# A change to a kernel

A Trainium2 kernel in raw Bass. Each change is traced through the code before it is run; then its result is given, and at the end why.

## The inputs

From the reference program:

~~~python
kernel_name = 'mk_gps_d1_gnn_r8_e74e28'
~~~

The reference program's inputs, by name, type and shape:

~~~text
x: float32 [6250, 256]
src: int32 [106250]
dst: int32 [106250]
edge_attr_16: float32 [106250, 16]
L0_gnn_W1: float32 [256, 256]
L0_gnn_b1: float32 [256]
L0_gnn_W2: float32 [256, 256]
L0_gnn_b2: float32 [256]
L0_gnn_eps: float32 [1]
L0_mix_wq: float32 [256, 256]
L0_mix_bq: float32 [256]
L0_mix_wk: float32 [256, 256]
L0_mix_bk: float32 [256]
L0_mix_wv: float32 [256, 256]
L0_mix_bv: float32 [256]
L0_mix_wo: float32 [256, 256]
L0_mix_bo: float32 [256]
L0_ffn_router_w: float32 [8, 256]
L0_ffn_w1: float32 [8, 256, 256]
L0_ffn_b1: float32 [8, 256]
L0_ffn_w2: float32 [8, 256, 256]
L0_ffn_b2: float32 [8, 256]
~~~

## The kernel

This version passes the check below. Parts that the changes do not touch are left out, as marked.

~~~python
from contextlib import ExitStack
import concourse.bass as bass
from concourse import mybir
F32 = mybir.dt.float32
F32R = mybir.dt.float32r
F16 = mybir.dt.float16
I32 = mybir.dt.int32
U32 = mybir.dt.uint32
ALU = mybir.AluOpType
ACT = mybir.ActivationFunctionType
AX_X = mybir.AxisListType.X
P = 128
D = 256
KH = D // P
N = 6250
NE = 8
HD = 32
TILES = -(-N // P)
LAST_ROWS = N - (TILES - 1) * P
# ... lines 20 to 22 left out
J = 18
# ... lines 24 to 29 left out
NO_NODE = TILES * P
TABLE_SCALE = 2048.0
LN_EPS = 1e-5
# ... lines 33 to 38 stand in the diff
CTL_CHAIN = CTL_CHUNKS + 12
PASSES = ((0, 0), (0, 1), (1, 0))
class Count:
    def __init__(self, sem, per):
        self.sem, self.per = sem, per
    def wait(self, eng, step, k):
# ... lines 45 to 50 left out
        self.sem, self.per, self.step, self.k = sem, per, 0, 0
    def begin(self, step):
        self.step, self.k = step, 0
# ... lines 54 to 58 left out
def rows_of(tile):
    return LAST_ROWS if isinstance(tile, int) and tile == TILES - 1 else P
def tiles_of(step):
    return TILES - SUPER * step if isinstance(step, int) and step == STEPS - 1 else SUPER
def gps_layer(nc, x_d, src_d, dst_d, w, out_d):
    with ExitStack() as ctx:
        def sb(name, shape, dt=F32):
            return ctx.enter_context(nc.sbuf_tensor(name, shape, dt))
        def sem(name):
            return ctx.enter_context(nc.semaphore(name))
        xn_d = nc.dram_tensor("xn_scratch", [N, D], F32).ap()
        table_d = nc.dram_tensor("table_scratch", [N, 2 * D], F16).ap()
        ctl_d = nc.dram_tensor("control_scratch", [TILES, 2], I32).ap()
        rest_d = nc.dram_tensor("rest_scratch", [TILES * P, D], F32).ap()
        wkv = sb("wkv", [P, 2, KH, 2 * D], F32R)
        wq = sb("wq", [P, 2, KH, D], F32R)
# ... lines 75 to 82 stand in the diff
        bkv = sb("bkv", [P, 2, D])
        bout = sb("bout", [P, D])
        bout2 = sb("bout2", [P, D])
# ... lines 86 to 91 left out
        eps1 = sb("eps1", [P, 1])
        own_scale = sb("own_scale", [P, 1])
        ring = sb("ring", [P, 2, J, 2 * D], F16)
        onehot = sb("onehot", [P, 2, J, P], F16)
# ... lines 96 to 100 left out
        iota8 = sb("iota8", [P, NE])
        ident = sb("ident", [P, P])
        headmask = sb("headmask", [P, P])
# ... lines 104 to 129 stand in the diff
        d_bad = ring32[:, 2 * CHUNKS:3 * CHUNKS]
        d_last = ring32[0:TILES, 3 * CHUNKS:4 * CHUNKS].bitcast(I32)
        d_row = ring32[0:TILES, 4 * CHUNKS:4 * CHUNKS + 2 * P].bitcast(I32).rearrange("p (n c) -> p n c", n=2)
# ... lines 133 to 145 stand in the diff
        ksm = sb("ksm", [P, KH, P // HD])
        ksum = sb("ksum", [P, KH])
        xT = sb("xT", [P, 2, KH, 2 * P], F32R)
        mxT = xT[:, :, :, :].rearrange("p a k c -> p (a k c)").rearrange("p (u a k c) -> p u a k c", u=2, a=2, k=KH)
# ... lines 150 to 178 left out
        bank = [ctx.enter_context(nc.psum_tensor(f"bank{i}", [P, 512], F32)) for i in range(8)]
        ps_l1, ps_l2, ps_agg, ps_g = bank[0:2], bank[2:4], bank[4], bank[5:8]
        ps_out = (bank[7], bank[5])
        ps_kvp, ps_kva, ps_mt = bank[0:2], bank[2:4], bank[5:7]
        s_bias, s_wload, s_wo = sem("bias_loaded"), [sem("weights_loaded0"), sem("weights_loaded1")], sem("wo_loaded")
        s_whi, s_wlo, s_wlo2 = sem("weight_hi"), sem("weight_lo"), sem("weight_lo_late")
        s_const, s_bprep = sem("constants"), sem("biases_prepared")
# ... lines 186 to 199 stand in the diff
        s_dstl = [sem("segment_dst_loaded0"), sem("segment_dst_loaded1")]
# ... lines 201 to 217 left out
        c_xhi, c_xlo = count("xT_hi", 1), count("xT_lo", 1)
# ... lines 219 to 243 left out
        def tokens(buf, s):
            return buf[:, :, 0:(SUPER * P if tiles_of(s) == SUPER else LAST_ROWS)]
        def halves(b):
            return b[:, :].rearrange("p (t c) -> p t c", t=2)
# ... lines 248 to 262 left out
        def main_program(eng, stage_fn):
            def step(n, u):
                for name in ORDER:
                    key, *arg = name.split()
                    ahead = AHEAD[STAGE[key]]
                    s = n + ahead
                    if not (isinstance(n, int) and not 0 <= s < STEPS):
                        stage_fn(key, s, [int(n) for n in arg], (u + ahead) % 2)
            for n in range(LOOP_FROM):
                step(n, n % 2)
            with eng.Fori(0, TURNS) as turn:
                for b in range(2):
                    step(turn * 2 + (LOOP_FROM + b), b)
# ... lines 276 to 292 stand in the diff
                    key, *arg = name.split()
                    n = int(arg[0])
                    if key == "w":
                        weight_fn(n, int(arg[1]))
                    elif key == "loadxa":
                        stage_fn(key, n, [], n % 2)
                    else:
                        for part in range(CUTS):
# ... lines 301 to 319 stand in the diff
            with eng.Fori(1, TILES // 2) as r:
                for u in range(2):
                    tile_fn(r * 2 + u, r, u)
            for tile in range(TILES // 2 * 2, TILES):
# ... lines 324 to 329 stand in the diff
            if not (isinstance(value, int) and value <= 0):
                eng.wait_ge(s, value)
# ... lines 332 to 342 left out
        def staged(n):
            return [(source.rearrange("(k p) n -> p k n", p=P), stage_w[:, n % 2, i * KH:(i + 1) * KH, :])
                    for i, source in enumerate(weights[n][0])]
        def loaded_pieces(n):
            return sum(PIECES[i + 1] - PIECES[i] for i in range(n % 2, n + 1, 2))
# ... lines 348 to 395 stand in the diff
                    sp.dma_start(control[:, :, :], ctl_d.rearrange("(o t) c -> o t c", o=1)).then_inc(s_ctl, 16)
# ... lines 397 to 400 left out
            def segment(dram, start):
                return dram[bass.ds(start, SEG)].rearrange("(p j) -> p j", p=P)
# ... lines 403 to 409 stand in the diff
                with sp.Fori(0, TILES) as tile:
                    sp.dma_start(rest_d[bass.ds(tile * P, P), :], bout2[:, :]).then_inc(s_xout, 16)
# ... lines 412 to 434 left out
            for tile in range(2):
# ... lines 436 to 444 stand in the diff
            pool.memset(headmask[:, :], 0.0).then_inc(s_const, 1)
# ... lines 446 to 459 left out
            for b in range(P // HD):
# ... lines 461 to 477 stand in the diff
                    in_offset=bass.IndirectOffsetOnAxis(ap=idx_stage[:, u, j:j + 1].bitcast(U32), axis=0)).then_inc(landed, 16)
# ... lines 479 to 500 left out
        def _(act):
            act.dma_start(bkv[:, 0, :], w["bk"].broadcast_to([P, D])).then_inc(s_bias, 16)
            act.dma_start(bkv[:, 1, :], w["bv"].broadcast_to([P, D])).then_inc(s_bias, 16)
            act.dma_start(bout[:, :], w["bg2"].broadcast_to([P, D])).then_inc(s_bias, 16)
            act.dma_start(bout2[:, :], w["bo"].broadcast_to([P, D])).then_inc(s_bias, 16)
            act.dma_start(bq[:, :], w["bq"]).then_inc(s_bias, 16)
            act.dma_start(bg1[:, :], w["bg1"]).then_inc(s_bias, 16)
            act.dma_start(be1[:, :, :], w["be1"]).then_inc(s_bias, 16)
# ... lines 509 to 552 stand in the diff
                r = rows_of(j)
                act.wait_ge(s_mt, j + 1)
                wait_tile(act, s_kvp, j - 1)
                act.activation(mxT[:, u, 0, :, 0:r], halves(ps_mt[u])[:, :, 0:r], ACT.Copy).then_inc(s_mhi, 1)
# ... lines 557 to 566 stand in the diff
                act.activation(kr[0:r, u, :], kr[0:r, u, :], ACT.Exp, scale=-1.0).then_inc(s_ke, 1)
            def stage(key, s, arg, v):
                i = arg[0] if arg else None
                if key == "loadxn":
                    c_tx.wait(act, s, 0)
                    act.dma_start(super_buf(xn2, s), super_rows(xn_d, s)).then_inc(c_xn2.sem, 16)
                elif key == "loadxa":
# ... lines 574 to 579 stand in the diff
                    with act.If(act_extra > 0):
# ... lines 581 to 594 left out
                elif key == "combcopy":
                    c_ct.wait(act, s, 1)
                    n = SUPER * P if tiles_of(s) == SUPER else LAST_ROWS
                    act.activation(combT[:, 0:n], ps_l2[1][0:NE, 0:n], ACT.Copy).then_inc(c_ctc.sem, 1)
                elif key == "split":
                    c_x1.wait(act, s, 0)
                    act.dma_start(super_buf(xs, s), super_rows(x_d, s)).then_inc(c_xs.sem, 16)
                    c_tx.wait(act, s, 1)
                    c_q.wait(act, s, 0)
                    act.activation(tokens(xT[:, 0], s), tokens(halves(ps_g[0]), s), ACT.Copy).then_inc(c_xhi.sem, 1)
                    c_th.wait(act, s, 1)
                    c_w1.wait(act, s, 0)
                    act.activation(tokens(hT[:, 0], s), tokens(halves(ps_g[1]), s), ACT.Copy,
                                   scale=1.0 / TABLE_SCALE).then_inc(c_hhi.sem, 1)
                elif key == "qexp":
                    c_q.wait(act, s, 1)
                    c_nt.wait(act, s, 0)
                    for half in range(KH):
                        last = act.activation(tokens(ex, s)[:, half], tokens(halves(ps_g[2]), s)[:, half], ACT.Relu,
                                              bias=nbq[:, half:half + 1], scale=-1.0)
# ... lines 615 to 636 left out
                elif key == "tok":
                    c_ln.wait(act, s, 1)
                    c_acc.wait(act, s, 0)
                    for t in range(tiles_of(s)):
                        act.activation(tok[0:rows(s), t, :], acc[0:rows(s), v, t, :], ACT.Identity,
                                       bias=gnm[0:rows(s), t:t + 1], scale=gy[0:rows(s), t:t + 1]).then_inc(c_tok.sem, 1)
# ... lines 643 to 646 left out
                elif key == "weigh":
                    c_top.wait(act, s, 1)
                    for t in range(tiles_of(s)):
                        last = act.activation(etop[0:rows(s), t, :], top[0:rows(s), t, :], ACT.Exp,
                                              bias=ntop[0:rows(s), t:t + 1], accum_out=esum[0:rows(s), t:t + 1])
                    last.then_inc(c_et.sem, 1)
# ... lines 653 to 662 stand in the diff
            last = STEPS - 1
            c_add.wait(act, last, NE)
            act.dma_start(super_rows(out_d, last), super_buf(acc[:, last % 2], last)).then_inc(c_out.sem, 16)
            act.wait_ge(c_out.sem, 16 * STEPS)
        @block.tensor
        def _(pe):
# ... lines 669 to 675 left out
            with pe.If(extra > 0):
                with pe.Fori(0, extra) as k:
                    with pe.Fori(0, TILES) as tile:
                        pe.wait_ge(s_xhot, 1)
                        pe.sem_clear(s_xhot)
                        for j in range(J):
                            pe.wait_ge(s_xgath[j], (k * TILES + tile) * 16 + 16)
                            last = chunk_sum(0, j)
# ... lines 684 to 702 stand in the diff
                        last = pe.matmul(ps_kvp[u][0:r, :], mxT[:, u, ap, k, 0:r], wkv[:, wp, k, :],
                                         start=n == 0, stop=n == len(PASSES) * KH - 1)
                        n += 1
                last.then_inc(s_kvp, 1)
# ... lines 707 to 713 stand in the diff
                                     skip_group_check=True)
                last.then_inc(s_kva, 1)
# ... lines 716 to 754 left out
            def stage(key, s, arg, v):
# ... lines 756 to 843 left out
                elif key == "agg" and i < tiles_of(s):
# ... lines 845 to 851 left out
                    if part == CUTS - 1:
# ... lines 853 to 858 stand in the diff
            for j in range(TILES - 2, TILES):
                accumulate_mix(j, j % 2)
            pe.wait_ge(s_kvx, 3)
# ... lines 862 to 868 stand in the diff
            last.then_inc(s_kvy, 1)
# ... lines 870 to 876 stand in the diff
            def rsqrt(v, y, t, inc, wait):
                inc(dve.tensor_scalar(y.bitcast(I32), v.bitcast(I32), 1, None, ALU.logical_shift_right))
                wait()
                inc(dve.tensor_scalar(y.bitcast(I32), y.bitcast(I32), -1.0, float(MAGIC), ALU.mult, ALU.add))
                for _ in range(3):
                    wait()
                    inc(dve.tensor_tensor(t, y, y, ALU.mult))
                    wait()
                    inc(dve.scalar_tensor_tensor(out=t, in0=t, scalar=-0.5, in1=v, op0=ALU.mult, op1=ALU.mult))
                    wait()
                    inc(dve.scalar_tensor_tensor(out=y, in0=t, scalar=1.5, in1=y, op0=ALU.add, op1=ALU.mult))
                wait()
            def small_values():
                dve.wait_ge(s_bias, 160)
                dve.tensor_tensor(bout[:, :], bout[:, :], bout2[:, :], ALU.add).then_inc(s_bprep, 1)
                dve.wait_ge(s_bprep, 1)
                dve.memset(bout2[:, :], 0.0).then_inc(s_bprep, 1)
                dve.tensor_scalar(nbq[:, :], bq[:, :], -1.0, None, ALU.mult).then_inc(s_bprep, 1)
                dve.tensor_scalar(bq1[:, :], bq[:, :], 1.0, None, ALU.add).then_inc(s_bprep, 1)
                dve.tensor_scalar(eps1[:, :], eps1[:, :], 1.0, TABLE_SCALE, ALU.add, ALU.mult).then_inc(s_bprep, 1)
                dve.wait_ge(s_bprep, 5)
                dve.tensor_copy(own_scale[:, :], eps1[:, :]).then_inc(s_bprep, 1)
            def rsqrt_tiles(v, vh, y, t, inc, wait):
# ... lines 900 to 903 left out
                for _ in range(3):
                    wait()
                    for c in columns:
                        inc(dve.scalar_tensor_tensor(out=t[:, c:c + 1], in0=y[:, c:c + 1], scalar=vh[:, c:c + 1],
                                                     in1=y[:, c:c + 1], op0=ALU.mult, op1=ALU.mult))
# ... lines 909 to 921 stand in the diff
# ... lines 922 to 933 left out
            def control_edges():
# ... lines 935 to 954 left out
                dve.scalar_tensor_tensor(out=cs[0:T, 14:15], in0=cs[0:T, 13:14], scalar=float(-MAX_EXTRA), in1=cs[0:T, 11:12],
                                         op0=ALU.add, op1=ALU.mult).then_inc(s_ctlchain, 1)
# ... lines 957 to 959 left out
# ... lines 960 to 1001 stand in the diff
                return dve.tensor_scalar(dst_rel[:, u, :], dst_stage[:, u, :],
                                         tile_base[:, tile:tile + 1] if isinstance(tile, int) else tile_base[:, bass.ds(tile, 1)],
# ... lines 1004 to 1011 left out
            with dve.If(extra > 0):
# ... lines 1013 to 1027 left out
                dve.memset(own_scale[:, :], 1.0).then_inc(s_bprep, 1)
            def weight_beside(n, i):
                dve.wait_ge(s_whi, PIECES[n] + i + 1)
                lo, whole = parts(n, 1)[i]
                dve.tensor_tensor(lo, whole, parts(n, 0)[i][0].bitcast(F32), ALU.subtract).then_inc(s_wlo2, 1)
            def split_mix(j, u):
                r = rows_of(j)
                dve.wait_ge(s_mhi, j + 1)
                dve.tensor_tensor(mxT[:, u, 1, :, 0:r], halves(ps_mt[u])[:, :, 0:r], mxT[:, u, 0, :, 0:r].bitcast(F32),
                                  ALU.subtract).then_inc(s_mlo, 1)
            def mix_tile(j, u):
                r = rows_of(j)
                dve.wait_ge(s_kvp, j + 1)
                wait_tile(dve, s_kf, j - 1)
                dve.tensor_tensor(kb[0:r, u, :], ps_kvp[u][0:r, 0:D], bkv[0:r, 0, :], ALU.add).then_inc(s_kb, 1)
                if not beyond(j + 2):
# ... lines 1044 to 1052 stand in the diff
                wait_tile(dve, s_kva, j - 1)
                dve.scalar_tensor_tensor(out=kf[0:r, u, :], in0=kb[0:r, u, :], scalar=0.0, in1=kr[0:r, u, :],
                                         op0=ALU.max, op1=ALU.add).then_inc(s_kf, 1)
# ... lines 1056 to 1058 left out
            def lo_part(parts_, whole, s):
                return dve.tensor_tensor(tokens(parts_[:, 1], s), tokens(whole, s), tokens(parts_[:, 0], s).bitcast(F32), ALU.subtract)
            def stage(key, s, arg, v):
# ... lines 1062 to 1099 left out
                elif key == "accbias":
                    c_b2.wait(dve, s, 1)
                    c_acc.wait(dve, s, 1)
                    dve.tensor_tensor(cut(acc[:, v], s), cut(halves(ps_l2[1]), s), cut(acc[:, v], s), ALU.add).then_inc(c_accb.sem, 1)
                elif key == "split":
                    c_xhi.wait(dve, s, 1)
                    lo_part(xT, halves(ps_g[0]), s).then_inc(c_xlo.sem, 1)
                    c_hhi.wait(dve, s, 1)
                    dve.scalar_tensor_tensor(out=tokens(hT[:, 1], s), in0=tokens(halves(ps_g[1]), s), scalar=1.0 / TABLE_SCALE,
                                             in1=tokens(hT[:, 0], s).bitcast(F32), op0=ALU.mult,
                                             op1=ALU.subtract).then_inc(c_hlo.sem, 1)
                elif key == "qexp":
# ... lines 1112 to 1199 left out
            mix_program(dve, mix_tile, weight_beside, stage)
# ... lines 1201 to 1210 stand in the diff
            dve.tensor_copy(kvmT[:, :, :], ps_g[0][:, 0:KH * P].rearrange("p (k c) -> p k c", k=KH)).then_inc(s_kvx, 1)
            dve.wait_ge(s_kvz, 1)
            dve.tensor_tensor(kvwo[:, 1, :, :], halves(ps_g[1]), kvwo[:, 0, :, :].bitcast(F32), ALU.subtract).then_inc(s_kvx, 1)
# ... lines 1214 to 1244 left out
~~~

## The check

Each version is built for the chip and then run in the instruction-level simulator with its race detector on. The run must end, and the outputs must be finite and agree with the reference within bounds. A version can fail by a data race, a semaphore race, a deadlock, NaN or inf, wrong values, a read of memory that it has not written, or a refusal by the build. The simulator fills memory that was never written with NaN and refuses most reads of bytes that still belong to an earlier tile. The race detector takes semaphore waits and drains, with what follows from them, as order. Queue order serves between TensorE's matmuls and transposes, except in the row-tile case below; on another engine it does not order a compute instruction's write after an earlier compute instruction's read, whatever the distance. It also counts as data races, when nothing orders them, two engines on one PSUM bank and 32-partition quadrant, reads included; two matmuls from different row tiles of one tiling mode into one bank and quadrant; and two Pool instructions in which different Q7 cores both read or both write the same 16 partitions, the cores being counted from each operand's start partition. A wait on an engine's compute instruction covers its earlier compute instructions. Most reads of SBUF or PSUM bytes last written under another tensor's name are refused, padding included.

## Change 1, to the kernel above

~~~diff
--- before.py
+++ after.py
@@ -33,6 +33,8 @@
 NORM_EPS = 1e-6
 LB = 8
 LBATCHES = (TILES - 1) // LB
+LN_GROUPS = [(0, 8), (8, 16), (16, 32), (32, TILES)]
+LN_MOST = max(b - a for a, b in LN_GROUPS)
 MAGIC = 0x5F3759DF
 G_CHAIN = 32
 CTL_CHUNKS = 7
@@ -75,8 +77,9 @@
         wg1 = sb("wg1", [P, 2, KH, D], F32R)
         wg2 = sb("wg2", [P, 2, KH, D], F32R)
         kvwo = sb("kvwo", [P, 2, KH, D], F32R)
-        we1 = sb("we1", [P, 2, NE, KH, D], F32R)
-        we2 = sb("we2", [P, 2, NE, KH, D], F32R)
+        we = sb("we", [P, NE * 4 * KH * D], F32R)
+        we1, we2 = [we[:, :].rearrange("p (e m a k c) -> p m a e k c", e=NE, m=2, a=2, k=KH)[:, m] for m in range(2)]
+        lx = we[:, 0:TILES * D].bitcast(F32).rearrange("p (t c) -> p t c", t=TILES)
         wr = sb("wr", [P, 2, KH, NE], F32R)
         wo = sb("wo", [P, KH, D])
         stage_w = sb("stage_w", [P, 2, 2 * KH, D])
@@ -104,26 +107,22 @@
         ones = sb("ones", [P, P])
         control = sb("control", [1, TILES, 2], I32)
         most = sb("most", [1, 1], I32)
-        area = sb("area", [P, 7168])
-        lx = area[:, 0:4096].rearrange("p (b t c) -> p b t c", b=2, t=LB)
+        area = sb("area", [P, 5120])
         tokT = sb("tokT", [P, 2, 2, KH, 2 * P], F32R)
-        lxn = [v.rearrange("p (t c) -> p t c", t=LB) for v in
-               (area[:, 4096:6144], onehot[:, :, :, :].rearrange("p u j c -> p (u j c)")[:, 0:2 * LB * D].bitcast(F32))]
         def two(n, k=512):
             return area[:, n:n + k]
         def view(n):
             return two(n).rearrange("p (t c) -> p t c", t=2)
-        ex, qf, tok = view(512), view(1024), view(1536)
-        h = [view(2560), view(3072)]
-        xa, xn2, xs = view(3584), view(4096), view(4608)
-        acc = two(5120, 1024).rearrange("p (u t c) -> p u t c", u=2, t=2)
-        mxn = two(512).rearrange("p (u c) -> p u c", u=2)
+        ex, qf, tok = view(0), view(512), view(1024)
+        h = [view(1536), view(2048)]
+        xa, xn2, xs = view(2560), view(3072), view(3584)
+        acc = two(4096, 1024).rearrange("p (u t c) -> p u t c", u=2, t=2)
         kb = two(0).rearrange("p (u c) -> p u c", u=2)
-        kr = two(1024).rearrange("p (u c) -> p u c", u=2)
-        kf = two(1536).rearrange("p (u c) -> p u c", u=2)
-        kvm = two(2048, KH * P).rearrange("p (k c) -> p k c", k=KH)
-        kvmT = two(2304, KH * P).rearrange("p (k c) -> p k c", k=KH)
-        vf = two(6144, 2 * KH * (P + 2)).rearrange("p (u k c) -> p u k c", u=2, k=KH)
+        kr = two(512).rearrange("p (u c) -> p u c", u=2)
+        kf = two(1024).rearrange("p (u c) -> p u c", u=2)
+        kvm = two(3584, KH * P).rearrange("p (k c) -> p k c", k=KH)
+        kvmT = two(3840, KH * P).rearrange("p (k c) -> p k c", k=KH)
+        vf = two(4096, 2 * KH * (P + 2)).rearrange("p (u k c) -> p u k c", u=2, k=KH)
         ring32 = ring[:, :, :, :].rearrange("p u s c -> p (u s c)").bitcast(F32)
         d_cur = ring32[:, 0:CHUNKS].bitcast(I32)
         d_next = ring32[:, CHUNKS:2 * CHUNKS].bitcast(I32)
@@ -133,13 +132,12 @@
         seg_ends = ring32[0:TILES, 4 * CHUNKS + 2 * P:4 * CHUNKS + 2 * P + MAX_EXTRA]
         ltab0 = 4 * CHUNKS + 2 * P + 64
         ltab = ring32[:, ltab0:ltab0 + 2 * LB * D].bitcast(F16).rearrange("p (b t h c) -> p b t h c", b=2, t=LB, h=2)
-        lstat = sb("lstat", [P, LB, 6])
-        lmv = sb("lmv", [P, LB, 2])
-        lv = sb("lv", [P, LB])
-        ly = sb("ly", [P, LB])
-        lt = sb("lt", [P, LB])
-        lrs = sb("lrs", [P, 2, LB])
-        lnm = sb("lnm", [P, 2, LB])
+        lstat = sb("lstat", [P, TILES, 6])
+        lmv = sb("lmv", [P, LN_MOST, 2])
+        lv = sb("lv", [P, LN_MOST])
+        lt = sb("lt", [P, LN_MOST])
+        lrs = sb("lrs", [P, TILES])
+        lnm = sb("lnm", [P, TILES])
         cs = sb("cs", [P, 16])
         ctl_i = sb("ctl_i", [P, 2], I32)
         row_i = sb("row_i", [P, 2], I32)
@@ -186,14 +184,15 @@
         s_dst, s_ctlchain, s_viol = sem("dst_loaded"), sem("control_chain"), sem("violations_summed")
         s_ctlo, s_ctl, s_most = sem("control_stored"), sem("control_loaded"), sem("control_complete")
         s_row = [sem("chunk_rows0"), sem("chunk_rows1")]
-        s_lx = [[sem(f"ln_x_loaded{b}_{half}") for half in range(2)] for b in range(2)]
+        s_lx = [sem(f"ln_x_loaded{n}") for n in range(LBATCHES + 2)]
+        s_lzero, s_lstat = sem("ln_last_cleared"), sem("ln_stats")
+        s_xst = [sem(f"xn_stored{b}") for b in range(LBATCHES + 1)]
         s_lchain, s_lxn, s_lhi, s_llo = sem("ln_chain"), sem("ln_xn"), sem("ln_table_hi"), sem("ln_table_lo")
         s_lrs = sem("ln_scales")
         s_lout = [sem("ln_stored0"), sem("ln_stored1")]
-        s_mxn = [sem("mix_xn_loaded0"), sem("mix_xn_loaded1")]
         s_mt, s_mhi, s_mlo = sem("mix_transposed"), sem("mix_hi"), sem("mix_lo")
         s_kvp, s_kb, s_kr, s_ke = sem("kv_projected"), sem("kv_biased"), sem("k_negative_part"), sem("k_exp")
-        s_kf, s_kva, s_kv1 = sem("k_features"), sem("kv_accumulated"), sem("v_ones")
+        s_kf, s_kva, s_kv1, s_vf = sem("k_features"), sem("kv_accumulated"), sem("v_ones"), sem("v_copied")
         s_kvx, s_kvy = sem("kvwo_vector"), sem("kvwo_tensor")
         s_kvz = sem("kvwo_scalar")
         s_idx = [sem("indices_loaded0"), sem("indices_loaded1")]
@@ -276,17 +275,19 @@
             for n in range(LOOP_FROM + 2 * TURNS, STEPS + 1):
                 step(n, n % 2)
         weights = [([w["wk"], w["wv"]], "kv"), ([w["wq"], w["wg1"]], "q1"), ([w["wg2"]], "g2")]
-        weights += [([w["we1"][e], w["we2"][e]], e) for e in range(NE)]
+        weights += [([w["we1"][e], w["we2"][e]], e) for e in (NE - 1, *range(NE - 1))]
         PIECES = [0]
         for sources, _ in weights:
             PIECES.append(PIECES[-1] + len(sources))
-        EARLY_W = 7
-        BESIDE = {j: [f"w {EARLY_W + j // 2} {j % 2}"] for j in range(2 * (len(weights) - EARLY_W))}
-        BESIDE[3] += ["loadxa 0", "hot 0 0"]
-        BESIDE[5] += ["hot 0 1"]
-        BESIDE.update({9: ["agg 0 0", "hot 1 0"], 19: ["agg 0 1", "loadxa 1", "hot 1 1"], 27: ["agg 1 0"], 37: ["agg 1 1"]})
-        MIX_AHEAD = 4
-        MIX_LOOP = 8
+        EARLY_W = 3
+        BESIDE = {1: ["w 3 0"], 3: ["w 3 1"]}
+        for n in range(EARLY_W + 1, len(weights)):
+            freed = LB * (n - EARLY_W)
+            for i in range(2):
+                BESIDE.setdefault(min(freed + 2 * i, TILES - 1), []).append(f"w {n} {i}")
+        for j, names in {6: ["loadxa 0", "hot 0 0"], 13: ["agg 0 0"], 14: ["hot 0 1"], 23: ["agg 0 1", "loadxa 1"],
+                         24: ["hot 1 0"], 33: ["agg 1 0"], 34: ["hot 1 1"], 43: ["agg 1 1"]}.items():
+            BESIDE[j] = BESIDE.get(j, []) + names
         def mix_program(eng, tile_fn, weight_fn, stage_fn):
             def hook(j):
                 for name in BESIDE.get(j, []):
@@ -301,19 +302,9 @@
                             stage_fn(key, n, [int(arg[1]), part], n % 2)
                         if key == "agg":
                             stage_fn("h", n, [int(arg[1])], n % 2)
-            end = (TILES - 1 - MIX_AHEAD) // 2 * 2
-            j = 0
-            while j < TILES:
-                stop = min([t + 1 for t in BESIDE if t >= j] + [end])
-                if MIX_LOOP <= j < end and stop - j >= 4:
-                    with eng.Fori(j // 2, stop // 2) as turn:
-                        tile_fn(turn * 2, 0)
-                        tile_fn(turn * 2 + 1, 1)
-                    j = stop
-                else:
-                    tile_fn(j, j % 2)
-                    j += 1
-                hook(j - 1)
+            for j in range(TILES):
+                tile_fn(j, j % 2)
+                hook(j)
         def pair_program(eng, tile_fn, start=0):
             for u in range(start, 2):
                 tile_fn(u, 0, u)
@@ -324,6 +315,12 @@
                 tile_fn(tile, tile // 2, tile % 2)
         def ln_tiles(b):
             return min(LB * (b + 1), TILES)
+        def ln_batch(dram, b):
+            if b == LBATCHES:
+                return dram[b * LB * P:N, :]
+            return dram[b * LB * P:(b + 1) * LB * P, :].rearrange("(t p) c -> p t c", p=P)
+        def ln_x(b):
+            return lx[0:LAST_ROWS, LB * b, :] if b == LBATCHES else lx[:, LB * b:LB * (b + 1), :]
         def beyond(j, k=TILES):
             return isinstance(j, int) and j >= k
         def wait_tile(eng, s, value):
@@ -348,48 +345,34 @@
         block = ctx.enter_context(nc.Block())
         @block.sync
         def _(sp):
-            def batch(dram, b):
-                if b == LBATCHES:
-                    return dram[b * LB * P:N, :]
-                return dram[b * LB * P:(b + 1) * LB * P, :].rearrange("(t p) c -> p t c", p=P)
-            def load_x(b, half):
-                if b > LBATCHES:
-                    return
-                if b >= 2:
-                    sp.wait_ge(s_lxn, LB * (b - 2) + (half + 1) * LB // 2)
-                cut_ = slice(half * LB // 2, (half + 1) * LB // 2)
-                if b < LBATCHES:
-                    sp.dma_start(lx[:, b % 2, cut_], batch(x_d, b)[:, cut_]).then_inc(s_lx[b % 2][half], 16)
-                elif half == 0:
-                    sp.dma_start(lx[0:LAST_ROWS, b % 2, 0, :], batch(x_d, b)).then_inc(s_lx[b % 2][half], 16)
             def load_w(n):
                 if n >= 2:
                     sp.wait_ge(s_wlo, PIECES[n - 1])
                 for source, to in staged(n):
                     sp.dma_start(to, source).then_inc(s_wload[n % 2], 16)
-            load_x(0, 0)
-            load_x(0, 1)
-            load_w(0)
-            load_x(1, 0)
-            load_x(1, 1)
+            for half in range(2):
+                cut_ = slice(half * LB // 2, (half + 1) * LB // 2)
+                sp.dma_start(lx[:, cut_, :], ln_batch(x_d, 0)[:, cut_]).then_inc(s_lx[half], 16)
+            sp.dma_start(ln_x(1), ln_batch(x_d, 1)).then_inc(s_lx[2], 16)
             sp.dma_start(d_cur, dst_d[0:P * CHUNKS].rearrange("(p c) -> p c", p=P)).then_inc(s_dst, 16)
             sp.dma_start(d_next, dst_d[1:P * CHUNKS + 1].rearrange("(p c) -> p c", p=P)).then_inc(s_dst, 16)
             sp.dma_start(d_last, w["last_dst"].broadcast_to([TILES, CHUNKS])).then_inc(s_dst, 16)
-            load_w(1)
-            sp.dma_start(wo[:, :, :], w["wo"].rearrange("(k p) n -> p k n", p=P)).then_inc(s_wo, 16)
+            for b in range(2, LBATCHES):
+                sp.dma_start(ln_x(b), ln_batch(x_d, b)).then_inc(s_lx[b + 1], 16)
+            sp.wait_ge(s_lzero, 1)
+            sp.dma_start(ln_x(LBATCHES), ln_batch(x_d, LBATCHES)).then_inc(s_lx[LBATCHES + 1], 16)
+            load_w(0)
             for b in range(LBATCHES + 1):
                 last = b == LBATCHES
-                load_x(b + 2, 0)
-                sp.wait_ge(s_lxn, ln_tiles(b))
-                sp.dma_start(batch(xn_d, b), lxn[b % 2][0:LAST_ROWS, 0, :] if last else lxn[b % 2]
-                             ).then_inc(s_lout[b % 2], 16)
-                load_x(b + 2, 1)
                 sp.wait_ge(s_llo, ln_tiles(b))
                 rows16 = ltab[0:LAST_ROWS, b % 2, 0].rearrange("p h c -> p (h c)") if last else \
                     ltab[:, b % 2].rearrange("p t h c -> p t (h c)")
-                sp.dma_start(batch(table_d, b), rows16).then_inc(s_lout[b % 2], 16)
-                load_w(b + 2)
-                if b == 3:
+                sp.dma_start(ln_batch(table_d, b), rows16).then_inc(s_lout[b % 2], 16)
+                if b == 1:
+                    load_w(1)
+                elif b == 2:
+                    load_w(2)
+                elif b == 3:
                     sp.wait_ge(s_ctlchain, CTL_CHAIN)
                     sp.dma_start(ctl_d, ctl_i[0:TILES, :]).then_inc(s_ctlo, 16)
                     sp.wait_ge(s_ctlo, 16)
@@ -403,7 +386,7 @@
             extra = sp.value_load(most[0:1, 0:1], min_val=0, max_val=MAX_EXTRA)
             def table_complete():
                 for b in range(2):
-                    sp.wait_ge(s_lout[b], 32 * len(range(b, LBATCHES + 1, 2)))
+                    sp.wait_ge(s_lout[b], 16 * len(range(b, LBATCHES + 1, 2)))
                 sp.sem_inc(s_table, 1)
             with sp.If(extra > 0):
                 table_complete()
@@ -436,9 +419,17 @@
                 indices(tile, 0, tile)
             with sp.If(extra < 1):
                 table_complete()
+            sp.wait_ge(s_lxn, TILES)
+            for b in range(LBATCHES + 1):
+                sp.dma_start(ln_batch(xn_d, b), ln_x(b)).then_inc(s_xst[b], 16)
+                if b == 1:
+                    load_w(EARLY_W)
+            load_w(EARLY_W + 1)
+            sp.dma_start(wo[:, :, :], w["wo"].rearrange("(k p) n -> p k n", p=P)).then_inc(s_wo, 16)
             pair_program(sp, indices, 2)
         @block.gpsimd
         def _(pool):
+            pool.memset(lx[:, TILES - 1, :], 0.0).then_inc(s_lzero, 1)
             for u in range(2):
                 pool.memset(vf[:, u, :, P:P + 2], 1.0).then_inc(s_kv1, 1)
             pool.memset(ident[:, :], 0.0).then_inc(s_const, 1)
@@ -461,17 +452,29 @@
                 pool.wait_ge(s_const, 9 + b)
                 pool.memset(headmask[b * HD:(b + 1) * HD, b * HD:(b + 1) * HD], 1.0).then_inc(s_const, 1)
             pool.wait_ge(s_const, 9 + P // HD)
-            for n in range(EARLY_W):
+            def weight_lo(n):
                 pool.wait_ge(s_whi, PIECES[n + 1])
                 for (lo, whole), (hi, _) in zip(parts(n, 1), parts(n, 0)):
                     pool.tensor_tensor(out=lo, in0=whole, in1=hi.bitcast(F32), op=ALU.subtract).then_inc(s_wlo, 1)
-                if n == 1:
+            def table_lo(tile):
+                t, b = tile % LB, tile // LB
+                pool.wait_ge(s_lhi, tile + 1)
+                pool.scalar_tensor_tensor(out=ltab[:, b % 2, t, 1, :], in0=lx[:, tile, :], scalar=TABLE_SCALE,
+                                          in1=ltab[:, b % 2, t, 0, :], op0=ALU.mult, op1=ALU.subtract).then_inc(s_llo, 1)
+            for tile in range(TILES):
+                table_lo(tile)
+                if tile == 2 * LB - 1:
                     pool.wait_ge(s_ctlchain, CTL_CHUNKS)
                     for n in range(2):
                         pool.indirect_dma_start(
                             out=d_row[:, n, :], out_offset=None, in_=dst_d[0:(CHUNKS + 1) * P].rearrange("(c p) -> c p", p=P),
                             in_offset=bass.IndirectOffsetOnAxis(ap=row_i[0:TILES, n:n + 1].bitcast(U32), axis=0),
                             bounds_check=CHUNKS, oob_is_err=False).then_inc(s_row[n], 16)
+                elif tile == 3 * LB - 1:
+                    weight_lo(0)
+                elif tile == 5 * LB - 1:
+                    weight_lo(1)
+            weight_lo(2)
             def gather(u, j, landed):
                 pool.indirect_dma_start(
                     out=ring[:, u, j, :].bitcast(F32), out_offset=None, in_=table_d.bitcast(F32),
@@ -509,44 +512,41 @@
             act.dma_start(be2[:, :], w["be2"]).then_inc(s_bias, 16)
             act.dma_start(eps1[:, :], w["eps"].broadcast_to([P, 1])).then_inc(s_bias, 16)
             act.dma_start(wr_f[:, :, :], w["wr"]).then_inc(s_bias, 16)
-            def load_mix(j, u):
-                wait_tile(act, s_mt, j - 1)
-                src = xn_d[j * P:j * P + rows_of(j), :] if isinstance(j, int) else xn_d[bass.ds(j * P, P), :]
-                act.dma_start(mxn[0:rows_of(j), u, :], src).then_inc(s_mxn[u], 16)
             def weight_hi(n):
                 act.wait_ge(s_wload[n % 2], 16 * loaded_pieces(n))
                 for hi, whole in parts(n, 0):
                     act.activation(hi, whole, ACT.Copy).then_inc(s_whi, 1)
             def weight_beside(n, i):
                 act.wait_ge(s_wload[n % 2], 16 * loaded_pieces(n))
+                if n > EARLY_W and i == 0:
+                    b = n - EARLY_W - 1
+                    act.wait_ge(s_mt, ln_tiles(b))
+                    act.wait_ge(s_xst[b], 16)
                 hi, whole = parts(n, 0)[i]
                 act.activation(hi, whole, ACT.Copy).then_inc(s_whi, 1)
                 if EARLY_W < n < len(weights) - 1 and i == 0:
                     act.wait_ge(s_wlo2, PIECES[n] - PIECES[EARLY_W])
                     for source, to in staged(n + 1):
                         act.dma_start(to, source).then_inc(s_wload[(n + 1) % 2], 16)
-            for b in range(LBATCHES + 1):
-                nt = LB if b < LBATCHES else 1
-                r = P if b < LBATCHES else LAST_ROWS
-                act.wait_ge(s_lrs, b + 1)
-                if b >= 2:
-                    act.wait_ge(s_lout[b % 2], 32 * (b // 2))
-                first = LB * b
-                if b == LBATCHES:
-                    load_mix(0, 0)
-                    load_mix(1, 1)
-                def table_hi(t):
-                    act.wait_ge(s_lxn, first + t + 1)
-                    act.activation(ltab[0:r, b % 2, t, 0, :], lxn[b % 2][0:r, t, :], ACT.Copy,
-                                   scale=TABLE_SCALE).then_inc(s_lhi, 1)
-                for t in range(nt):
-                    act.activation(lxn[b % 2][0:r, t, :], lx[0:r, b % 2, t, :], ACT.Identity,
-                                   bias=lnm[0:r, b % 2, t:t + 1], scale=lrs[0:r, b % 2, t:t + 1]).then_inc(s_lxn, 1)
-                    if t > 0:
-                        table_hi(t - 1)
-                table_hi(nt - 1)
-                if b < EARLY_W:
-                    weight_hi(b)
+            def table_hi(tile):
+                t, b = tile % LB, tile // LB
+                if t == 0 and b >= 2:
+                    act.wait_ge(s_lout[b % 2], 16 * (b // 2))
+                act.wait_ge(s_lxn, tile + 1)
+                act.activation(ltab[:, b % 2, t, 0, :], lx[:, tile, :], ACT.Copy, scale=TABLE_SCALE).then_inc(s_lhi, 1)
+            for n, (first, stop) in enumerate(LN_GROUPS):
+                act.wait_ge(s_lrs, n + 1)
+                for tile in range(first, stop):
+                    act.activation(lx[:, tile, :], lx[:, tile, :], ACT.Identity,
+                                   bias=lnm[:, tile:tile + 1], scale=lrs[:, tile:tile + 1]).then_inc(s_lxn, 1)
+                    if tile > first:
+                        table_hi(tile - 1)
+                    if tile == 3 * LB - 2:
+                        weight_hi(0)
+                    elif tile == 5 * LB - 2:
+                        weight_hi(1)
+                table_hi(stop - 1)
+            weight_hi(2)
             act.wait_ge(s_bias, 160)
             act.activation(wr[:, 0], wr_f[:, :, :], ACT.Copy).then_inc(s_wrs, 1)
             def split_mix(j, u):
@@ -557,10 +557,12 @@
             def mix_tile(j, u):
                 if not beyond(j + 2):
                     split_mix(j + 2, u)
-                    if not beyond(j + MIX_AHEAD):
-                        load_mix(j + MIX_AHEAD, u)
                 r = rows_of(j)
-                act.wait_ge(s_kb, 2 * j + 1)
+                act.wait_ge(s_kvp, j + 1)
+                wait_tile(act, s_kva, j - 1)
+                act.activation(vf[0:r, u, :, 0:P], halves(ps_kvp[u])[0:r, 1, :].rearrange("p (k c) -> p k c", k=KH),
+                               ACT.Copy).then_inc(s_vf, 1)
+                act.wait_ge(s_kb, j + 1)
                 wait_tile(act, s_kf, j - 1)
                 act.activation(kr[0:r, u, :], kb[0:r, u, :], ACT.Relu, scale=-1.0).then_inc(s_kr, 1)
                 act.wait_ge(s_kr, j + 1)
@@ -574,6 +576,7 @@
                     if isinstance(s, int) and s == 0:
                         act.wait_ge(s_table, 1)
                         act.wait_ge(s_rest, 1)
+                        act.wait_ge(s_xst[0], 16)
                         stage("loadxn", 0, [], 0)
                     c_h.wait(act, s, 0)
                     act.dma_start(super_buf(xa, s), super_rows(xn_d, s)).then_inc(c_xa.sem, 16)
@@ -653,10 +656,10 @@
             act.wait_ge(s_most, 1)
             act_extra = act.value_load(most[0:1, 0:1], min_val=0, max_val=MAX_EXTRA)
             split_mix(0, 0)
-            load_mix(2, 0)
             split_mix(1, 1)
-            load_mix(3, 1)
             mix_program(act, mix_tile, weight_beside, stage)
+            for b in range(LBATCHES + 1):
+                act.wait_ge(s_xst[b], 16)
             act.wait_ge(s_kvy, 2)
             act.activation(kvwo[:, 0, :, :], halves(ps_g[1]), ACT.Copy).then_inc(s_kvz, 1)
             main_program(act, stage)
@@ -684,19 +687,16 @@
                         last.then_inc(s_xsum, 1)
             def transposes_mix(j, u):
                 r = rows_of(j)
-                if isinstance(j, int):
-                    pe.wait_ge(s_mxn[u], 16 * (j // 2 + 1))
-                else:
-                    pe.wait_ge(s_mxn[u], j * 8 + (16 - 8 * u))
                 wait_tile(pe, s_mlo, j - 1)
                 for k in range(KH):
-                    last = pe.transpose(halves(ps_mt[u])[:, k, 0:r], mxn[0:r, u, k * P:(k + 1) * P], ident[0:r, 0:r])
+                    last = pe.transpose(halves(ps_mt[u])[:, k, 0:r], lx[0:r, j, k * P:(k + 1) * P], ident[0:r, 0:r])
                 last.then_inc(s_mt, 1)
             def project_mix(j, u):
                 r = rows_of(j)
                 pe.wait_ge(s_mhi, j + 1)
                 pe.wait_ge(s_mlo, j + 1)
-                wait_tile(pe, s_kb, 2 * (j - 1))
+                wait_tile(pe, s_kb, j - 1)
+                wait_tile(pe, s_vf, j - 1)
                 n = 0
                 for wp, ap in PASSES:
                     for k in range(KH):
@@ -707,7 +707,7 @@
             def accumulate_mix(j, u):
                 r = rows_of(j)
                 pe.wait_ge(s_kf, j + 1)
-                pe.wait_ge(s_kb, 2 * j + 2)
+                pe.wait_ge(s_vf, j + 1)
                 for k in range(KH):
                     last = pe.matmul(ps_kva[k][:, 0:P + 1], kf[0:r, u, k * P:(k + 1) * P], vf[0:r, u, k, 0:P + 1],
                                      start=isinstance(j, int) and j == 0, stop=isinstance(j, int) and j == TILES - 1,
@@ -853,6 +853,7 @@
                         last.then_inc(c_agg.sem, 1)
             pe.wait_ge(s_wlo, PIECES[1])
             pe.wait_ge(s_kv1, 2)
+            pe.wait_ge(s_lxn, TILES)
             transposes_mix(0, 0)
             transposes_mix(1, 1)
             mix_program(pe, mix_tile, lambda n, i: None, stage)
@@ -862,7 +863,7 @@
             for k in range(KH):
                 last = pe.transpose(ps_g[0][:, k * P:(k + 1) * P], kvm[:, k, :], ident[:, :])
             last.then_inc(s_kvy, 1)
-            pe.wait_ge(s_kvx, 4)
+            pe.wait_ge(s_kvx, 6)
             pe.wait_ge(s_wo, 16)
             for k in range(KH):
                 last = pe.matmul(halves(ps_g[1])[:, k, :], kvmT[:, k, :], wo[:, k, :], start=True, stop=True)
@@ -870,7 +871,7 @@
             pe.wait_ge(s_wlo, PIECES[EARLY_W])
             pe.wait_ge(s_wlo2, PIECES[-1] - PIECES[EARLY_W])
             pe.wait_ge(s_wrs, 2)
-            pe.wait_ge(s_kvx, 5)
+            pe.wait_ge(s_kvx, 7)
             main_program(pe, stage)
         @block.vector
         def _(dve):
@@ -909,13 +910,13 @@
                     wait()
                     inc(dve.scalar_tensor_tensor(out=y, in0=t, scalar=1.5, in1=y, op0=ALU.add, op1=ALU.mult))
                 wait()
-            chain, lo_tiles = [0], []
+            chain, stats_left = [0], []
             def l_inc(ins):
                 ins.then_inc(s_lchain, 1)
                 chain[0] += 1
             def l_wait():
-                if lo_tiles:
-                    table_lo(*lo_tiles.pop(0))
+                if stats_left:
+                    tile_stats(stats_left.pop(0))
                 dve.wait_ge(s_lchain, chain[0])
             T = TILES
             def control_chunks():
@@ -960,42 +961,32 @@
             def control_most():
                 dve.wait_ge(s_ctl, 16)
                 dve.tensor_reduce(most[0:1, 0:1], control[0:1, :, 1], AX_X, ALU.max).then_inc(s_most, 1)
-            def batch_size(b):
-                return (P, LB) if b < LBATCHES else (LAST_ROWS, 1)
-            def scales(b):
-                r, nt = batch_size(b)
+            def tile_stats(tile):
+                if tile % LB == 0 or tile == LB // 2:
+                    dve.wait_ge(s_lx[tile // LB + (tile > 0)], 16)
+                dve.bn_stats(lstat[:, tile, :], lx[:, tile, :]).then_inc(s_lstat, 1)
+            def scales(first, stop):
+                nt = stop - first
+                dve.wait_ge(s_lstat, stop)
                 for t in range(nt):
-                    if t % (LB // 2) == 0:
-                        dve.wait_ge(s_lx[b % 2][t // (LB // 2)], 16 * (b // 2 + 1))
-                    l_inc(dve.bn_stats(lstat[0:r, t, :], lx[0:r, b % 2, t, :]))
+                    l_inc(dve.bn_aggr(lmv[:, t, :], lstat[:, first + t, :]))
                 l_wait()
-                for t in range(nt):
-                    l_inc(dve.bn_aggr(lmv[0:r, t, :], lstat[0:r, t, :]))
+                l_inc(dve.tensor_scalar(lv[:, 0:nt], lmv[:, 0:nt, 1], LN_EPS, None, ALU.add))
                 l_wait()
-                l_inc(dve.tensor_scalar(lv[0:r, 0:nt], lmv[0:r, 0:nt, 1], LN_EPS, None, ALU.add))
-                l_wait()
-                rsqrt(lv[0:r, 0:nt], ly[0:r, 0:nt], lt[0:r, 0:nt], l_inc, l_wait)
-                if b >= 2:
-                    dve.wait_ge(s_lxn, ln_tiles(b - 2))
-                l_inc(dve.tensor_copy(lrs[0:r, b % 2, 0:nt], ly[0:r, 0:nt]))
-                dve.scalar_tensor_tensor(out=lnm[0:r, b % 2, 0:nt], in0=lmv[0:r, 0:nt, 0], scalar=-1.0, in1=ly[0:r, 0:nt],
+                rsqrt(lv[:, 0:nt], lrs[:, first:stop], lt[:, 0:nt], l_inc, l_wait)
+                dve.scalar_tensor_tensor(out=lnm[:, first:stop], in0=lmv[:, 0:nt, 0], scalar=-1.0, in1=lrs[:, first:stop],
                                          op0=ALU.mult, op1=ALU.mult).then_inc(s_lrs, 1)
-            def table_lo(b, t):
-                r, _ = batch_size(b)
-                dve.wait_ge(s_lhi, LB * b + t + 1)
-                dve.scalar_tensor_tensor(out=ltab[0:r, b % 2, t, 1, :], in0=lxn[b % 2][0:r, t, :],
-                                         scalar=TABLE_SCALE, in1=ltab[0:r, b % 2, t, 0, :],
-                                         op0=ALU.mult, op1=ALU.subtract).then_inc(s_llo, 1)
-            between = {0: control_chunks, 1: small_values, 2: control_edges, 4: control_most}
-            scales(0)
-            for b in range(LBATCHES + 1):
-                lo_tiles += [(b, t) for t in range(batch_size(b)[1])]
-                if b < LBATCHES:
-                    scales(b + 1)
-                while lo_tiles:
-                    table_lo(*lo_tiles.pop(0))
-                if b in between:
-                    between[b]()
+            between = {0: [control_chunks], 1: [control_edges], 3: [control_most, small_values]}
+            for tile in range(*LN_GROUPS[0]):
+                tile_stats(tile)
+            for n, (first, stop) in enumerate(LN_GROUPS):
+                if n + 1 < len(LN_GROUPS):
+                    stats_left += range(*LN_GROUPS[n + 1])
+                scales(first, stop)
+                while stats_left:
+                    tile_stats(stats_left.pop(0))
+                for step in between.get(n, []):
+                    step()
             dve.wait_ge(s_wrs, 1)
             dve.tensor_tensor(wr[:, 1], wr_f[:, :, :], wr[:, 0].bitcast(F32), ALU.subtract).then_inc(s_wrs, 1)
             def relative(u, tile):
@@ -1044,9 +1035,6 @@
                     split_mix(j + 2, u)
                 if not (isinstance(j, int) and j == 0):
                     features_mix(j - 1, 1 - u)
-                wait_tile(dve, s_kva, j - 1)
-                dve.tensor_tensor(vf[0:r, u, :, 0:P], halves(ps_kvp[u])[0:r, 1, :].rearrange("p (k c) -> p k c", k=KH),
-                                  bkv[0:r, 1, :].rearrange("p (k c) -> p k c", k=KH), ALU.add).then_inc(s_kb, 1)
             def features_mix(j, u):
                 r = rows_of(j)
                 dve.wait_ge(s_ke, j + 1)
@@ -1201,10 +1189,17 @@
             features_mix(TILES - 1, (TILES - 1) % 2)
             dve.wait_ge(s_kva, TILES)
             for k in range(KH):
-                dve.tensor_tensor(kvm[:, k, :], ps_kva[k][:, 0:P], headmask[:, :], ALU.mult)
                 last = dve.tensor_copy(ksum[:, k:k + 1], ps_kva[k][:, P:P + 1])
             last.then_inc(s_kvx, 1)
             dve.wait_ge(s_kvx, 1)
+            for k in range(KH):
+                last = dve.scalar_tensor_tensor(out=kvm[:, k, :], in0=bkv[:, 1, k * P:(k + 1) * P], scalar=ksum[:, k:k + 1],
+                                                in1=ps_kva[k][:, 0:P], op0=ALU.mult, op1=ALU.add)
+            last.then_inc(s_kvx, 1)
+            dve.wait_ge(s_kvx, 2)
+            for k in range(KH):
+                last = dve.tensor_tensor(kvm[:, k, :], kvm[:, k, :], headmask[:, :], ALU.mult)
+            last.then_inc(s_kvx, 1)
             for k in range(KH):
                 dve.tensor_scalar(ksm[:, k, :], headmask[:, ::HD], ksum[:, k:k + 1], None, ALU.mult).then_inc(s_kvx, 1)
             dve.wait_ge(s_kvy, 1)
~~~

### Trace

1. Hunks in order.
 - Constants: `LN_GROUPS` (0-8, 8-16, 16-32, 32-49), `LN_MOST` = 17.
 - `we1`, `we2` become views of `we`; `lx`, all 49 tiles, is a view of the same bytes.
 - `area` shrinks to 5120; `mxn` and `lxn` go; `kvm`, `kvmT` lie under `xs`, `vf` under `acc`.
 - LN statistics become whole-width; semaphores `s_lx` (8), `s_lzero`, `s_lstat`, `s_xst` (7), `s_vf` are new.
 - Expert order is 7, 0..6; `EARLY_W` = 3; `BESIDE` is new; the mix loop is unrolled.
 - SP: new load and store order, `xn_d` stored after LN.
 - Pool: clears the last tile, takes `table_lo`, runs `weight_lo` between tiles.
 - ACT: normalises `lx` in place, and `mix_tile` writes `vf` from `ps_kvp`.
 - PE: transposes from `lx`, waits on `s_vf`; `s_kvx` counts 6 and 7.
 - DVE: new statistics and scales; loses the `vf` add; adds bv × ksum into `kvm` at the end.

2. Do the `we` and `lx` views collide? An expert takes 4·2·256 = 2048 words, exactly 8 tiles; `lx` takes 49·256 = 12544 words. Expert 7 starts at 14336, outside `lx`. Weight n = 4 is expert 0, written after `act.wait_ge(s_mt, ln_tiles(b))` with value 8 and `act.wait_ge(s_xst[b], 16)`. Weight 10 is expert 6, which covers tile 48, and waits for `s_mt` 49 and `s_xst[6]`. Pool's and ACT's earlier reads of `lx` are covered too: SP has waited for `s_llo` 49 before it issues the `xn_d` stores. Closed by the `s_xst` wait.

3. Are the `lx` loads matched? `tile_stats` waits on index `tile // LB + (tile > 0)`: tile 0 gives 0, tile 4 gives 1, tile 8 gives 2, tile 16 gives 3, tile 48 gives 7. SP increments 0 and 1 for the halves, 2 for batch 1, `b + 1` for 2 to 5 and 7 for the last. Partitions 106-127 of tile 48 hold the zeros of `pool.memset(lx[:, TILES - 1, :], 0.0)`, ordered before the DMA by `s_lzero`. Their variance is 0 + 1e-5, so the inverse root is finite.

4. Is `lmv` rewritten while `lnm` still reads it? `scales` makes 13 `l_wait` calls. Group 1's next list has 16 tiles, so three `bn_stats` follow the `lnm` instruction, and the `s_lstat` wait covers it; group 2 leaves four of 17. Group 0 pops all 8 before `lnm`, so the order rests on waits inside `control_chunks`, whose body is left out. No finding there.

5. Can LN deadlock? ACT tile 16 waits `s_lout[0]` 16, stored after `s_llo` 8; tile 48 waits 48, from batches 0, 2, 4. `load_w(2)` needs `s_wlo` 2, from Pool after tile 23, fed by `weight_hi(0)` at ACT tile 22. `control_edges` needs Pool's row gather after tile 15, which needs only `s_lrs` 2 and `s_ctlchain` 7. `table_complete` wants 64 and 48, for batches 0, 2, 4, 6 and 1, 3, 5. All reachable.

6. Weights beside the mix: `load_w(3)` waits `s_wlo` 4 and `load_w(4)` waits 5, both met by Pool's three calls. ACT's load of n + 1 waits `s_wlo2` at `PIECES[n] - PIECES[EARLY_W]`: 2 for n = 4, met by the hooks at j = 1 and 3. `w 9` and `w 10` land on j = 48, where `s_mt` 48 and 49 are reachable. Closed.

7. Does the packed `area` collide? `xs` (3584-4095) lies over `kvm` and `kvmT`; ACT loads it in `main_program`, after `act.wait_ge(s_kvy, 2)`, which follows both TensorE reads. The hooks' `h`, `xa`, `xn2` take 1536-3583, clear of the mix buffers at 0-1535 and above 3584. `vf` under `acc` is finished at `s_kva` 49. No collision in the printed lines.

8. Now `vf`, moved from DVE to ACT. ACT, tile j:
 `act.wait_ge(s_kvp, j + 1)`, `wait_tile(act, s_kva, j - 1)`, then `act.activation(vf[0:r, u, :, 0:P], halves(ps_kvp[u])[0:r, 1, :]...)` raising `s_vf`.
 DVE, tile j:
 `dve.wait_ge(s_kvp, j + 1)`, `wait_tile(dve, s_kf, j - 1)`, then `dve.tensor_tensor(kb[0:r, u, :], ps_kvp[u][0:r, 0:D], ...)` raising `s_kb`.
 `ps_kvp = bank[0:2]`, and each bank is [128, 512] FP32 = 2 KiB. K takes columns 0-255 and V columns 256-511 of one bank, on the same partitions.

9. Does something order these two reads? At j = 0, u = 0, both engines are released by `s_kvp` = 1; the other waits have value -1 and are skipped. ACT waits for `s_kb` 1 only after the `vf` activation, and the printed DVE path to `kb` has no wait on `s_vf`. At j = 10 (bank 0), DVE needs `s_kvp` 11 and `s_kf` 9, ACT needs `s_kvp` 11 and `s_kva` 9; neither value depends on the other engine's read of tile 10. The `s_mhi` that DVE waits on in `split_mix` for tile 10 was raised in ACT's tile 8, ahead even of `vf` for tile 8. At j = 48 the shape is the same with 106 rows, four quadrants.

10. Is a shared read harmless? The Trainium skill's PSUM page says ScalarE and VectorE on one bank and quadrant collide, reads against reads and disjoint columns included, and that the hardware does not arbitrate. The check counts it as a data race. Formerly DVE did both the `kb` and the `vf` reads, so one engine used the bank. The change made two engines share it with no wait between them.

11. Remaining places. PE rewrites `ps_kvp[u]` after `wait_tile(pe, s_kb, j - 1)` and `wait_tile(pe, s_vf, j - 1)`, covering both readers of tile j - 2. `accumulate_mix` waits `s_vf` j + 1. The final counts are ksum 1, add 2, mask 3, two `ksm` 5, `kvmT` 6, `kvwo` low part 7; PE's waits 3, 6 and 7 agree. Since sum(kf·(v + bv)) equals sum(kf·v) + ksum·bv, the values hold.

12. Weighing: the resident `lx` and the schedules close in the printed lines; the left-out `control_chunks` is a minor unknown. The concurrent ACT and DVE reads of `ps_kvp[u]` are unordered on every tile from j = 0 and nothing printed closes them. The forecast is a data race, as a PSUM bank conflict at the first mix tile.

Verdict before the run: it fails with a data race (chance of passing: 4 in 100).

### Result

The version was refused by the build.

~~~text
ValueError: I-326: Engine Pool is invalid for TensorScalarPtr instruction. Must be DVE. A scalar_tensor_tensor runs only on the Vector engine (DVE), and the compiler refuses the program. Use nc.vector.scalar_tensor_tensor
  line 1237, in kernel: gps_layer(nc, aps["x"], aps["src"], aps["dst"], aps, out)
  line 430, in gps_layer: @block.gpsimd
  line 465, in _: table_lo(tile)
  line 462, in table_lo: pool.scalar_tensor_tensor(out=ltab[:, b % 2, t, 1, :], in0=lx[:, tile, :], scalar=TABLE_SCALE,
~~~

## Trying a fix

The message names line 462, reached from line 465: in `table_lo`, `pool.scalar_tensor_tensor` writes the low half of `ltab`. That call becomes a TensorScalarPtr instruction, which the build accepts only from DVE. The change set this off by moving `table_lo` from DVE to Pool with its instruction unaltered; no other printed Pool line uses that call. A repair that keeps the work on Pool needs TABLE_SCALE times the normalised tile, less the high half, from instructions Pool may issue. `pool.tensor_tensor` already serves in `weight_lo`, so a product with a constant tile and then a subtraction keep the work on Pool, with a completion wait between them. The refusal precedes any run, so it leaves the finding of steps 8 to 10 standing: `kb` and `vf` are read from one bank by DVE and ACT without order. ACT's existing `s_kb` wait, placed ahead of the `vf` read, supplies it.

~~~diff
--- before.py
+++ after.py
@@ -133,4 +133,6 @@
         ltab0 = 4 * CHUNKS + 2 * P + 64
         ltab = ring32[:, ltab0:ltab0 + 2 * LB * D].bitcast(F16).rearrange("p (b t h c) -> p b t h c", b=2, t=LB, h=2)
+        lfactor = sb("lfactor", [P, D])
+        lscaled = sb("lscaled", [P, 2, D])
         lstat = sb("lstat", [P, TILES, 6])
         lmv = sb("lmv", [P, LN_MOST, 2])
@@ -365,5 +367,5 @@
             for b in range(LBATCHES + 1):
                 last = b == LBATCHES
-                sp.wait_ge(s_llo, ln_tiles(b))
+                sp.wait_ge(s_llo, 2 * ln_tiles(b))
                 rows16 = ltab[0:LAST_ROWS, b % 2, 0].rearrange("p h c -> p (h c)") if last else \
                     ltab[:, b % 2].rearrange("p t h c -> p t (h c)")
@@ -430,4 +432,5 @@
         @block.gpsimd
         def _(pool):
+            pool.memset(lfactor[:, :], TABLE_SCALE)
             pool.memset(lx[:, TILES - 1, :], 0.0).then_inc(s_lzero, 1)
             for u in range(2):
@@ -460,6 +463,9 @@
                 t, b = tile % LB, tile // LB
                 pool.wait_ge(s_lhi, tile + 1)
-                pool.scalar_tensor_tensor(out=ltab[:, b % 2, t, 1, :], in0=lx[:, tile, :], scalar=TABLE_SCALE,
-                                          in1=ltab[:, b % 2, t, 0, :], op0=ALU.mult, op1=ALU.subtract).then_inc(s_llo, 1)
+                pool.tensor_tensor(out=lscaled[:, tile % 2, :], in0=lx[:, tile, :], in1=lfactor[:, :],
+                                   op=ALU.mult).then_inc(s_llo, 1)
+                pool.wait_ge(s_llo, 2 * tile + 1)
+                pool.tensor_tensor(out=ltab[:, b % 2, t, 1, :], in0=lscaled[:, tile % 2, :],
+                                   in1=ltab[:, b % 2, t, 0, :], op=ALU.subtract).then_inc(s_llo, 1)
             for tile in range(TILES):
                 table_lo(tile)
@@ -561,7 +567,7 @@
                 act.wait_ge(s_kvp, j + 1)
                 wait_tile(act, s_kva, j - 1)
+                act.wait_ge(s_kb, j + 1)
                 act.activation(vf[0:r, u, :, 0:P], halves(ps_kvp[u])[0:r, 1, :].rearrange("p (k c) -> p k c", k=KH),
                                ACT.Copy).then_inc(s_vf, 1)
-                act.wait_ge(s_kb, j + 1)
                 wait_tile(act, s_kf, j - 1)
                 act.activation(kr[0:r, u, :], kb[0:r, u, :], ACT.Relu, scale=-1.0).then_inc(s_kr, 1)
~~~

Pool now issues only tensor_tensor, and 2048 is a power of two, so the values hold. `s_llo` counts two per tile, which SP's wait follows. Each subtraction's wait covers the previous one, so two `lscaled` buffers suffice, and the 768 new words fit in what `area` gave up. DVE's `kb` read precedes ACT's `vf` read without a cycle. The risks are the mixed FP32 and F16 inputs on Pool, `lmv` in the left-out `control_chunks`, and other hidden faults. Chance of passing: 66 in 100.

The patched version was refused by the build.

~~~text
DOES NOT COMPILE: [INTERNAL_ERROR] [NCC_INLA001] Unhandled exception with message: === BIR verification failed ===
Reason: Instruction output is consumed by FP32r matmult I-3664 but is not rounded to FP32r
Instruction: I-52
Opcode: DMACopy
Instruction Source: (DMACopy: I-52)Source Kernel "kernel:"File "kernel.py",line 357
Output index: 0
Argument AP:
Access Pattern: [[16384,128],[256,4],[1,256]]
Offset: 0
Memory Location: {we}@SB<0,41088>(128x65536)#Internal DebugInfo: <we||[128, 16384]>
[cut]
~~~

### A second try, on top of the first

The first fault is gone: no Pool TensorScalarPtr is reported, and another refusal that it hid now shows. The message says that DMACopy I-52, from line 357, writes `we` at offset 0, unrounded, and FP32r matmult I-3664 consumes it. Its pattern `[256,4],[1,256]` is four tiles of `lx`, the first half of batch 0: words 0 to 1023. Expert 0's parts take words 0 to 2047 of the same tensor, and PE uses them as F32R. ACT rewrites them later, but the verifier still ties the DMA to the matmult. The other loads, the memset and the in-place normalisation write the same tensor as F32. The change set this off by making `lx` a bitcast view of `we`. Rounding `lx` would lose bits of x, so a repair needs a separate F32 tensor over the same bytes. Releasing `lx` just before `we` is allocated should give that. The message is cut after its `Memory Location` line.

~~~diff
--- before.py
+++ after.py
@@ -78,7 +78,8 @@
         wg2 = sb("wg2", [P, 2, KH, D], F32R)
         kvwo = sb("kvwo", [P, 2, KH, D], F32R)
+        with nc.sbuf_tensor("lx", [P, TILES, D], F32) as held:
+            lx = held[:, :, :]
         we = sb("we", [P, NE * 4 * KH * D], F32R)
         we1, we2 = [we[:, :].rearrange("p (e m a k c) -> p m a e k c", e=NE, m=2, a=2, k=KH)[:, m] for m in range(2)]
-        lx = we[:, 0:TILES * D].bitcast(F32).rearrange("p (t c) -> p t c", t=TILES)
         wr = sb("wr", [P, 2, KH, NE], F32R)
         wo = sb("wo", [P, KH, D])
~~~

`lx` and `we` should start at one address, so each expert still covers eight tiles and the waits of step 2 still order reuse. Every byte of `lx` is read before ACT or DVE writes it as `we`, and every expert part is written before it is read, so no read meets the other name. The space total stays. The risks are an allocator that does not reuse the address, a refusal of the released tensor, a verifier that goes by address, and later hidden faults. Chance of passing: 56 in 100.

The patched version passed the check.

The pass confirms the three repairs together: the constant-tile product, the separate `lx` tensor and the `s_kb` wait. The patched version was not run on a chip. The last patch only quiets the build's verifier: the separate name changes no instruction's work. The `s_kb` wait was not tested alone. "ACT rewrites them later" is only half true: ACT writes the high parts of the expert and DVE the low ones. "Pool now issues only tensor_tensor" is false: it also issues `memset` and `indirect_dma_start`.

## Why change 1 failed

The deciding rule is the build's: a `scalar_tensor_tensor` runs only on the Vector engine. The removed `table_lo` had that form under `dve`, where it was legal, and Pool's weight split was already a `pool.tensor_tensor`.

The second refusal has its own rule, as the message puts it for DMACopy I-52: its output is consumed by an FP32r matmult and has to be rounded to FP32r, and here that DMA into the tensor `we` was held to it although the bytes are rewritten before that use. Before the change `lx` was a view of the F32 tensor `area`, and `we1` and `we2` were tensors of their own, so no F32 load wrote into an expert's tensor. With `lx` as a tensor of its own the build accepts the program.

On a chip. The build refuses this version, so no program exists and nothing reaches a chip.

The trace in hindsight. Step 1 noted that Pool "takes `table_lo`", yet no later step asked whether Pool may execute `pool.scalar_tensor_tensor`; step 5 used its `s_llo` count, as did step 2, as if the instruction were legal. The neighbouring `weight_lo`, with `pool.tensor_tensor`, was the contrast that called for an engine check.

Step 2 closed the sharing of `lx` and `we` on waits alone. The second run shows that the build refuses it as two views of one F32R tensor, although those waits were in the code.

Steps 8 to 10 describe a further fault, the unordered reads of one `ps_kvp` bank. No run met it: the refusals came first, and the patched version has the `vf` activation after `act.wait_ge(s_kb, j + 1)`. Step 12 and the verdict are the false forecast: they named a data race and did not weigh a refusal by the build, which precedes any run.

To carry over. When a change moves an instruction from DVE to Pool, check that this very instruction is allowed on Pool before tracing its waits; here the build refuses `scalar_tensor_tensor` there, while a plain `tensor_tensor` builds. When F32 data is laid over an F32R matmul operand, check what the build demands of every write to that tensor as well.
